# A change to a kernel

A Trainium2 kernel in raw Bass. Each change is traced through the code before it is run; then its result is given, and at the end why.

## The inputs

From the reference program:

~~~python
kernel_name = 'mk_conv_preact_d2_conv_nchw64_r2_4a0ae2'
~~~

The reference program's inputs, by name, type and shape:

~~~text
x: float32 [16, 32, 112, 112]
L1_conv_gn1_w: float32 [32]
L1_conv_gn1_b: float32 [32]
L1_conv_conv1_w: float32 [32, 33, 3, 3]
L1_conv_conv1_b: float32 [32]
L1_conv_gn2_w: float32 [32]
L1_conv_gn2_b: float32 [32]
L1_conv_conv2_w: float32 [32, 33, 3, 3]
L1_conv_conv2_b: float32 [32]
L1_conv_gn3_w: float32 [32]
L1_conv_gn3_b: float32 [32]
~~~

## The kernel

This version passes the check below. Parts that the changes do not touch are left out, as marked.

~~~python
from contextlib import ExitStack
import numpy as np
import concourse.bass as bass
from concourse import mybir
F32 = mybir.dt.float32
F16 = mybir.dt.float16
I32 = mybir.dt.int32
ALU = mybir.AluOpType
ACT = mybir.ActivationFunctionType
AX_X = mybir.AxisListType.X
RMAX = bass.bass_isa.ReduceOp.max
C = 32
H = 112
NA = H // 2
NB = NA + 1
PADA = NA + 2
PB = NB + 1
SLOTS = 2
STEPS = 6
DT = 1.0 / STEPS
EPS = 1e-5
BANKS = 5
TILES1 = [8] + [7] * 7
TILES2 = [8] * 7
PARTS_A = [14] * 4
PARTS_B = [14, 14, 14, 15]
NP = 4
CQ = C // 2
NBATCH = CQ // 4
PIECE = CQ * H * H // 128
Z1, Z2, Y, IZ, IY, X0 = range(6)
MID, FOUR, FIVE, LAST_MID, LAST = range(5)
STATS = {
    MID: [(Z1, 0), (Z1, 1), (X0, 0), (Z2, 0), (Y, 0), (Z2, 1), (Y, 1)],
    FOUR: [(Z1, 0), (Z1, 1), (Z2, 0), (Y, 0), (Z2, 1), (Y, 1), (IZ, 0)],
    FIVE: [(Z1, 0), (IZ, 1), (Z1, 1), (IY, 0), (Z2, 0), (IY, 1), (Z2, 1)],
    LAST_MID: [(Z1, 0), (Z1, 1), (Z2, 0), (Y, 0), (Z2, 1), (Y, 1)],
    LAST: [(Z1, 0), (Z1, 1), (Z2, 0), (Z2, 1)],
}
POSTS = {k: [e for e in v if e[0] != X0] for k, v in STATS.items()}
PRES = {MID: [(Z1, 0), (Z1, 1), (Z2, 0), (Z2, 1)],
        FOUR: [(Z1, 0), (Z1, 1), (Z2, 0), (IZ, 0), (Z2, 1)],
        FIVE: [(Z1, 0), (IZ, 1), (Z1, 1), (Z2, 0), (Z2, 1)],
        LAST_MID: [(Z1, 0), (Z1, 1), (Z2, 0), (Z2, 1)],
        LAST: [(Z1, 0), (Z1, 1), (Z2, 0), (Z2, 1)]}
START_PLAN = {(0, 1): (0,), (0, 2): (1,), (0, 5): (2,), (1, 2): (3,), (1, 4): (6,)}
NPOST = 4
NHALF_STEPS = 10
MEAN, E2, MS, ES, VAR, VE, RSTD, SC, BI = range(9)
G1, B1, G2, B2, G3, B3, CB1, CB2 = range(8)
LO_ROW = 32
def offsets(rows):
    return [sum(rows[:k]) for k in range(len(rows))]
def dct_matrix():
    k = np.arange(H)[:, None].astype(np.float64)
    m = np.arange(H)[None, :].astype(np.float64)
    d = np.cos(np.pi * (2.0 * m + 1.0) * k / (2.0 * H))
    scale = np.full((H, 1), np.sqrt(2.0 / H))
    scale[0, 0] = np.sqrt(1.0 / H)
    return (scale * d).astype(np.float32)
def constants():
    d = dct_matrix()
    dct = np.stack([d.T, d.T.reshape(H, NA, 2).transpose(0, 2, 1).reshape(H, H)], axis=1)
    p = np.arange(128)
    same = (p[:, None] % C == p[None, :] % C).astype(np.float32)
    mats = np.zeros((128, 3, 128), np.float32)
    mats[:, 0] = same / 4
    mats[:, 1] = same / (H * H)
    mats[:, 2] = 0.5 / H
    coef = np.zeros((128, 2, 4, 128), np.float32)
    for conv in range(2):
        for q in range(4):
            rx, ry = q // 2, q % 2
            top, left = (ry == 1, rx == 1) if conv == 0 else (ry == 0, rx == 0)
            for ky in range(3):
                for kx in range(3):
                    row = [0.0] * 8
                    if top and ky == 0:
                        row[0] = -1.0
                        row[1] = float(left and kx == 0)
                        row[2] = float(not left and kx == 2)
                    if not top and ky == 2:
                        row[3] = -1.0
                        row[4] = float(left and kx == 0)
                        row[5] = float(not left and kx == 2)
                    row[6] = -float(left and kx == 0)
                    row[7] = -float(not left and kx == 2)
                    coef[3 * ky + kx, conv, q, 0:8] = row
                    coef[3 * ky + kx, conv, q, LO_ROW:LO_ROW + 8] = row
    ind = np.zeros((128, RIM), np.float16)
    for n, at in ((NB, RIM1), (NA, RIM2)):
        for base in (0, LO_ROW):
            ind[base, at:at + n] = 1
            ind[base + 1, at] = 1
            ind[base + 2, at + n - 1] = 1
            ind[base + 3, at + n:at + 2 * n] = 1
            ind[base + 4, at + n] = 1
            ind[base + 5, at + 2 * n - 1] = 1
    for base in (0, LO_ROW):
        ind[base + 6, RIMC::2] = 1
        ind[base + 7, RIMC + 1::2] = 1
    return dct, mats, coef, ind
RIM1, RIM2, RIMC = 0, 2 * NB, 2 * NB + 2 * NA
RIM = RIMC + 16
def build(nc, x, wt, w0, par, dct_c, mats_c, coef_c, ind_c, x1d, yd, out):
    B = x.shape[0]
    GROUPS = B // SLOTS
    NHALF = 2 * B
    HALVES = 2 * SLOTS
    with ExitStack() as ctx:
        def sb(name, shape, dt=F32):
            return ctx.enter_context(nc.sbuf_tensor(name, shape, dt))
        def pb(name):
            return ctx.enter_context(nc.psum_tensor(name, [128, 512], F32))
        def sem(name):
            return ctx.enter_context(nc.semaphore(name))
        y = [sb(f"y{s}", [128, NA * NA]) for s in range(SLOTS)]
        z = [sb(f"z{s}", [128, (NB + 1) * NB]) for s in range(SLOTS)]
        ha = [sb(f"ha{s}", [128, 2, PADA * PADA], F16) for s in range(SLOTS)]
        hb = [sb(f"hb{s}", [128, 2, (NB + 1) * PB], F16) for s in range(SLOTS)]
        xa = [sb(f"xa{s}", [128, NA * NA]) for s in range(SLOTS)]
        bn = [sb(f"bnt{s}", [128, 10, 6]) for s in range(SLOTS)]
# ... lines 123 to 132 left out
        m0 = sb("m0", [H, 6, 2 * CQ])
        bn0b = sb("bn0b", [H, CQ, 6])
        m0b = sb("m0b", [H, 6, 2 * CQ])
        fin = sb("fin", [128, 3, PIECE])
        xsb = fin[:].rearrange("p a n -> p (a n)")[0:H, 0:CQ * H].rearrange("h (c w) -> h c w", c=CQ)
        xnb = fin[:].rearrange("p a n -> p (a n)")[0:H, CQ * H:2 * CQ * H].rearrange("h (c w) -> h c w", c=CQ)
        x1b = y[1][0:H, 0:CQ * H].rearrange("h (c r j) -> h c r j", c=CQ, r=2)
        FIRST, SECOND = (xs[:], xn[:], x1s[:], bn0[:], m0[:]), (xsb, xnb, x1b, bn0b[:], m0b[:])
        w1 = sb("w1", [128, 4, 2, 128], F16)
        w2 = sb("w2", [128, 4, 2, 128], F16)
        rim_w = sb("rim_w", [128, 2, STEPS, 128], F16)
        rim_i = sb("rim_i", [128, RIM], F16)
        cbias = sb("cbias", [128, 2, STEPS])
        dct = sb("dct", [H, 2, H])
        mats = sb("mats", [128, 3, 128])
        prm = sb("prm", [128, 8])
        gb = sb("gb", [128, 8])
        half = sb("half", [128, CQ])
        epsc = sb("epsc", [128, 2])
        last_shift = sb("last_shift", [128, SLOTS])
        bias_now = sb("bias_now", [128, 2])
        zero = sb("zero", [128, 1])
        ones = sb("ones", [128, 1])
        cps = [pb(f"cps{i}") for i in range(BANKS)]
        sps = pb("sps")
        tps = pb("tps")
        xps = pb("xps")
        setup_in = sem("setup_in")
        s_set = sem("s_set")
        s_max = sem("s_max")
        s_rimps = sem("s_rimps")
        set_done = sem("set_done")
        pool_set = sem("pool_set")
        tile_done = sem("tile_done")
        evac_done = sem("evac_done")
        bn_done = sem("bn_done")
        pre_done = sem("pre_done")
        stat_done = sem("stat_done")
        stat_read = sem("stat_read")
        post_done = sem("post_done")
        pow_done = sem("pow_done")
        r_done = sem("r_done")
        hi_done = sem("hi_done")
        lo_done = sem("lo_done")
        rim_zero = sem("rim_zero")
        sp_gate = sem("sp_gate")
        bias_set = sem("bias_set")
        dve_gate = sem("dve_gate")
        pool_gate = sem("pool_gate")
        pz = sem("pz")
        yup_done = sem("yup_done")
        sq_done = sem("sq_done")
        fin_done = sem("fin_done")
        y_out = [sem(f"y_out{s}") for s in range(SLOTS)]
        y_new = [sem(f"y_new{s}") for s in range(SLOTS)]
        xa_in = [sem(f"xa_in{s}") for s in range(SLOTS)]
        ibn_done = sem("ibn_done")
        y0_done = sem("y0_done")
        isq_done = sem("isq_done")
        shift_set = sem("shift_set")
        xs_in = sem("xs_in")
        xsb_in = sem("xsb_in")
        s_m0 = sem("s_m0")
        pow0 = sem("pow0")
        s_xn = sem("s_xn")
        s_xnb = sem("s_xnb")
        t_done = sem("t_done")
        ts_done = sem("ts_done")
        xp_done = sem("xp_done")
        x1_done = sem("x1_done")
        x1_out = sem("x1_out")
        x1b_out = sem("x1b_out")
        fin_in = sem("fin_in")
        add_done = sem("add_done")
        out_done = sem("out_done")
        x1_tail = sem("x1_tail")
        y_tail = [sem(f"y_tail{s}") for s in range(SLOTS)]
        add_tail = [sem(f"add_tail{s}") for s in range(SLOTS)]
        out_tail = sem("out_tail")
        def tiles_before(g, s):
            return 8 + 30 * (STEPS * g + s)
        def parts_before(g, s):
            return 2 * NP + 4 * NP * (STEPS * g + s)
        def events_before(table, first, g, s, kind):
            mid, four, five = (len(table[k]) for k in (MID, FOUR, FIVE))
            if kind in (LAST_MID, LAST):
                in_group = len(table[LAST_MID]) * s
            else:
                in_group = 4 * mid + four if kind == FIVE else mid * s
            return first + (4 * mid + four + five) * g + in_group
        def stats_before(g, s, kind):
            return events_before(STATS, HALVES + 2 * SLOTS, g, s, kind)
        def posts_before(g, s, kind):
            return events_before(POSTS, 2 * SLOTS, g, s, kind)
        def pres_before(g, s, kind):
            return events_before(PRES, SLOTS, g, s, kind)
        def first_place(n):
            return n - SLOTS
        def tail_sum(engine, slot, k):
            def piece(t, at=0):
                return t[:, at:at + PIECE]
            o = piece(z[slot], k * PIECE).rearrange("p (n j r) -> p n r j", j=NA, r=2)
            a = piece(xa[slot], k * PIECE).rearrange("p (n r j) -> p n r j", j=NA, r=2)
            b = tail_y(slot, k).rearrange("p (n r j) -> p n r j", j=NA, r=2)
            engine.tensor_tensor(o, a, b, ALU.add).then_inc(add_tail[slot], 1)
        def tail_y(slot, k):
            return fin[:, k, :] if slot == 0 else y[0][:, k * PIECE:(k + 1) * PIECE]
        x_half = x.rearrange("b (f c) h w -> (b f) h c w", f=2)
        x1_half = x1d.rearrange("b (f c) h r j -> (b f) h c (r j)", f=2)
# ... lines 242 to 244 left out
        def grid_a_in_dram(t, b, q):
            rx, ry = q // 2, q % 2
            v = t.rearrange("b c (i e) r j -> b e r c i j", e=2)
            if isinstance(b, int):
                return v[b, ry, rx]
            return v[bass.ds(b, 1), ry, rx].rearrange("b c i j -> (b c) i j")
        def col(t, slot, kind, k, n=1):
            return t[:, slot, kind, k:k + n]
        block = ctx.enter_context(nc.Block())
        @block.sync
        def _(sp):
            def setup_loads():
                for dst, src in ((prm, par), (mats, mats_c), (rim_i, ind_c)):
                    sp.dma_start(dst[:], src).then_inc(setup_in, 16)
                sp.dma_start(z[0][:, 0:2 * 9 * C], wt).then_inc(setup_in, 16)
                sp.dma_start(z[1][:, 0:256], w0).then_inc(setup_in, 16)
                sp.dma_start(z[1][:, 256:256 + 1024], coef_c).then_inc(setup_in, 16)
                sp.dma_start(dct[:], dct_c).then_inc(setup_in, 16)
            def load_half(index, n):
                sp.wait_ge(x1_done, NBATCH * n + 1)
                sp.dma_start(xs[:], x_half[bass.ds(index, 1)].rearrange("a h c w -> (a h) c w")).then_inc(xs_in, 16)
            def load_first(image, k):
                dst, arrived = ((xs[:], xs_in), (xsb, xsb_in))[k]
                sp.dma_start(dst, x_half[2 * image + k]).then_inc(arrived, 16)
            def store_first(image, k):
                src, left = ((x1s[:], x1_out), (x1b, x1b_out))[k]
                sp.dma_start(x1_half[2 * image + k], src.rearrange("h c r j -> h c (r j)")).then_inc(left, 16)
            def store_half(n):
                sp.wait_ge(x1_done, NBATCH * (n + 1) + 1)
                sp.dma_start(x1_half[bass.ds(n, 1)].rearrange("a h c w -> (a h) c w"),
                             x1s[:].rearrange("h c r j -> h c (r j)")).then_inc(x1_out, 16)
            def load_start(slot, b):
                for q in range(4):
                    sp.dma_start(xa[slot][q * C:(q + 1) * C, :].rearrange("c (i j) -> c i j", j=NA),
                                 grid_a_in_dram(x1d, b, q)).then_inc(xa_in[slot], 16)
            def new_state(slot, n):
                sp.wait_ge(y0_done, n)
                sp.dma_start(y[slot][:], xa[slot][:]).then_inc(y_new[slot], 16)
            def last_piece(g, n):
                at = bass.ds((n + NHALF - HALVES) % NHALF, 1)
                sp.wait_ge(out_done, 16 * n + 16)
                sp.sem_inc(sp_gate, 1)
                sp.wait_ge(isq_done, SLOTS * (g + 1) + 1)
                sp.dma_start(fin[:, 0, :], x1_piece[at].rearrange("a p n -> (a p) n")).then_inc(fin_in, 16)
                sp.dma_start(fin[:, 1, :], y_piece[at].rearrange("a p n -> (a p) n")).then_inc(fin_in, 16)
                sp.wait_ge(add_done, n + 2)
                sp.dma_start(out_piece[at].rearrange("a p n -> (a p) n"),
                             fin[:, 2, :]).then_inc(out_done, 16)
            sp.sem_inc(out_done, 16 * (HALVES + 1))
            sp.sem_inc(fin_in, 32 * HALVES)
            sp.sem_inc(x1_out, 16)
            load_first(0, 0)
            load_first(0, 1)
# ... lines 298 to 310 left out
            def store_state(g, slot):
                sp.wait_ge(fin_done, 2 * (SLOTS * g + slot + 1))
                for q in range(4):
                    sp.dma_start(grid_a_in_dram(yd, g * SLOTS + slot, q),
                                 y[slot][q * C:(q + 1) * C, :].rearrange("c (i j) -> c i j", j=NA)
                                 ).then_inc(y_out[slot], 16)
            LG = GROUPS - 1
            with sp.Fori(0, LG) as g:
# ... lines 319 to 326 left out
                for slot in range(SLOTS):
                    store_state(g, slot)
                    sp.wait_ge(y_out[slot], 64 * g + 64)
                    sp.sem_inc(sp_gate, 1)
                    new_state(slot, SLOTS * (g + 1) + slot + 1)
            with sp.Fori(0, HALVES) as s:
# ... lines 333 to 340 left out
            def state_back(slot):
                sp.wait_ge(y_out[slot], 64 * GROUPS)
                for k in range(2):
                    sp.dma_start(tail_y(slot, k), y_piece[LG * HALVES + 2 * slot + k]).then_inc(y_tail[slot], 16)
            def results(slot):
                for k in range(2):
                    sp.wait_ge(add_tail[slot], k + 1)
                    sp.dma_start(out_piece[LG * HALVES + 2 * slot + k], z[slot][:, k * PIECE:(k + 1) * PIECE]
                                 ).then_inc(out_tail, 16)
# ... lines 350 to 361 left out
        def _(pool):
            def rsqrt(slot, kind, n):
                pool.wait_ge(post_done, NPOST * n + 2)
                nc.gpsimd.tensor_tensor(col(small, slot, kind, RSTD), col(small, slot, kind, VE),
                                        half[:, 0:1], ALU.pow).then_inc(pow_done, 1)
            def zero_rim(slot, lo, rim, own):
                v = hb[slot][:].rearrange("p l (i j) -> p l i j", j=PB)
                for k, (r0, rows) in enumerate(zip(offsets(PARTS_B), PARTS_B)):
                    part, first, last = slice(r0, r0 + rows), slice(0, 1), slice(NB - 1, NB)
                    places = [(0, 64, part, first), (64, 128, part, last)]
                    if k == 0:
                        places += [(0, 32, first, slice(0, NB)), (64, 96, first, slice(0, NB))]
                    if k == NP - 1:
                        places += [(32, 64, last, slice(0, NB)), (96, 128, last, slice(0, NB))]
                    pool.wait_ge(lo_done, lo + k + 1)
                    pool.sem_inc(pool_gate, 1)
                    for m, (p0, p1, ri, rj) in enumerate(places):
                        ins = nc.gpsimd.memset(v[p0:p1, :, ri, rj], 0.0)
                        if m < len(places) - 1:
                            ins.then_inc(pz, 1)
                            own = own + 1
                            pool.wait_ge(pz, own)
                        else:
                            ins.then_inc(rim_zero, 1)
                            pool.wait_ge(rim_zero, rim + k + 1)
                        pool.sem_inc(pool_gate, 1)
            def per_channel(v):
                return v.rearrange("p (c o) -> p c o", o=1).broadcast_to([H, CQ, H])
            def half_rsqrt(n, m):
                pool.wait_ge(s_m0, NHALF_STEPS * (n + 1))
                nc.gpsimd.tensor_tensor(m[:, 4, 0:CQ], m[:, 3, CQ:2 * CQ], half[0:H, :], ALU.pow).then_inc(pow0, 1)
            def centre_half():
                nc.gpsimd.tensor_tensor(xn[:], xs[:], per_channel(m0[:, 2, 0:CQ]), ALU.subtract).then_inc(s_xn, 1)
            def scale_half(n):
                pool.wait_ge(s_xn, 2 * first_place(n) + 1)
                pool.wait_ge(pow0, n + 1)
                nc.gpsimd.tensor_tensor(xn[:], xn[:], per_channel(m0[:, 4, 0:CQ]), ALU.mult).then_inc(s_xn, 1)
            def last_add(n):
                pool.wait_ge(fin_in, 32 * n + 32)
                o = fin[:, 2, :].rearrange("p (n j r) -> p n r j", j=NA, r=2)
                a = fin[:, 0, :].rearrange("p (n r j) -> p n r j", j=NA, r=2)
                b = fin[:, 1, :].rearrange("p (n r j) -> p n r j", j=NA, r=2)
                nc.gpsimd.tensor_tensor(o, a, b, ALU.add).then_inc(add_done, 1)
            def setup():
                for slot in range(SLOTS):
                    pool.memset(z[slot][:, NB * NB:], 0.0).then_inc(pool_set, 1)
                    pool.memset(ha[slot][:], 0.0).then_inc(pool_set, 1)
                pool.wait_ge(s_max, 1)
                for conv in range(2):
                    nc.gpsimd.partition_all_reduce(epsc[:, conv:conv + 1], small[:, 0, conv, 0:1], 128, RMAX
                                                   ).then_inc(pool_set, 1)
            pool.memset(half[:], -0.5).then_inc(pool_set, 1)
            pool.wait_ge(pool_set, 1)
            pool.sem_inc(add_done, HALVES + 1)
            for image in range(SLOTS):
                half_rsqrt(2 * image, m0)
# ... lines 418 to 424 left out
            for slot in range(SLOTS):
                rsqrt(slot, IZ, 2 * slot)
                rsqrt(slot, IY, 2 * slot + 1)
            PZ = 8
            def step(g, s, kind):
                lo, rim = parts_before(g, s), 2 * NP * (STEPS * g + s)
                own = 2 * PZ * (STEPS * g + s)
                first = posts_before(g, s, kind)
                for n, (what, slot) in enumerate(POSTS[kind]):
                    rsqrt(slot, what, first + n)
                    if what == Z1:
                        zero_rim(slot, lo + NP * slot, rim + NP * slot, own + PZ * slot)
                    if kind == MID and (what, slot) == (Z2, 0):
                        half_rsqrt(HALVES * (g + 1) + s, m0)
                        centre_half()
                    if kind == MID and (what, slot) == (Y, 0):
                        scale_half(HALVES * (g + 1) + s)
                if kind == MID:
                    with pool.If(g > 0):
                        last_add(g * HALVES + s)
# ... lines 445 to 459 left out
        def _(act):
            def set_bias(conv, t, n):
                src = cbias[:, conv, t:t + 1] if isinstance(t, int) else cbias[:, conv, bass.ds(t, 1)]
                nc.scalar.activation(bias_now[:, conv:conv + 1], src, ACT.Identity).then_inc(bias_set, 1)
                act.wait_ge(bias_set, n + 1)
            def evacuate(slot, conv, k, i, n):
                rows = (TILES1, TILES2)[conv]
                width = (NB, NA)[conv]
                r0, r = offsets(rows)[k], rows[k]
                act.wait_ge(tile_done, n + i + 1)
                nc.scalar.activation(z[slot][:, r0 * width:(r0 + r) * width], cps[i % BANKS][:, 0:r * width],
                                     ACT.Identity, bias=bias_now[:, conv:conv + 1]).then_inc(evac_done, 1)
            def activate(slot, kind, k):
                if kind == Z1:
                    lo = offsets(PARTS_B)[k] * NB
                    n = PARTS_B[k] * NB
                else:
                    lo = offsets(PARTS_A)[k] * NA
                    n = PARTS_A[k] * NA
                src = {Z1: z, Y: y, IY: xa}[kind][slot]
                nc.scalar.activation(z[slot][:, lo:lo + n], src[:, lo:lo + n], ACT.Relu,
                                     bias=col(small, slot, kind, BI), scale=col(small, slot, kind, SC)
                                     ).then_inc(r_done, 1)
            def start_state(slot, n, post):
                act.wait_ge(post_done, post)
                nc.scalar.activation(xa[slot][:], xa[slot][:], ACT.Identity, bias=col(small, slot, IZ, BI),
                                     scale=col(small, slot, IZ, SC), accum_out=isum[:, slot, 0:1]
                                     ).then_inc(y0_done, 1)
            def start_squares(slot, n, adds=None):
                act.wait_ge(y0_done, n + 1)
                act.wait_ge(isq_done, n + 1)
                unread = z[1][:, 0:NA * NA]
                if adds is not None:
                    act.wait_ge(add_done, adds)
                    unread = fin[:, 0:2, :].rearrange("p a n -> p (a n)")
                nc.scalar.activation(unread, xa[slot][:], ACT.Square,
                                     accum_out=isum[:, slot, 1:2]).then_inc(isq_done, 1)
            def batch_copy(b, n):
                act.wait_ge(t_done, n + 1)
                nc.scalar.copy(ts[:, b % 2, :, :].rearrange("p c k -> p (c k)"), tps[0:H, 0:4 * H]
                               ).then_inc(ts_done, 1)
# ... lines 501 to 524 left out
                def posted(what, slot):
                    return NPOST * (posts_before(g, s, kind) + POSTS[kind].index((what, slot)) + 1)
                def final_state(slot, k):
                    act.wait_ge(yup_done, yup + NP * slot + 2 * k + 2)
                    act.wait_ge(post_done, posted(Z2, slot))
                    lo, m = k * NA * NA // 2, NA * NA // 2
                    nc.scalar.activation(y[slot][:, lo:lo + m], y[slot][:, lo:lo + m], ACT.Identity,
                                         bias=last_shift[:, slot:slot + 1]).then_inc(fin_done, 1)
# ... lines 533 to 592 left out
        def _(dve):
            chain = [0]
            def link(ins):
                chain[0] += 1
                ins.then_inc(s_set, 1)
                dve.wait_ge(s_set, chain[0])
            def go(ins):
                chain[0] += 1
                ins.then_inc(s_set, 1)
            def settled():
                dve.wait_ge(s_set, chain[0])
# ... lines 604 to 687 left out
            def finish_setup():
                for slot in range(SLOTS):
                    go(nc.vector.tensor_copy(shift[:, slot:slot + 1], gb[:, 5:6]))
                settled()
                nc.vector.tensor_copy(epsc[:], gb[:, 6:8]).then_inc(set_done, 1)
            def power_of_two(v, fl, inv):
                link(nc.vector.tensor_scalar(v, v, 1e-18, 1e18, ALU.max, ALU.min))
                link(nc.vector.tensor_scalar(fl.bitcast(I32), v.bitcast(I32), 0x7F800000, None, ALU.bitwise_and))
                link(nc.vector.tensor_scalar(inv.bitcast(I32), fl.bitcast(I32), -1.0, float(254 << 23),
                                             ALU.mult, ALU.add))
            def tile_stats(slot, conv, k, n):
                dve.wait_ge(evac_done, n + 1)
                if conv == 1:
                    r0, r = offsets(TILES2)[k], TILES2[k]
# ... lines 702 to 712 left out
                if k == 7:
                    nc.vector.bn_stats(bn[slot][0:32, 8, :], v[0:32, NB - 1, 1:NB])
                    nc.vector.bn_stats(bn[slot][64:96, 8, :], v[64:96, NB - 1, 0:NB - 1])
                    nc.vector.bn_stats(bn[slot][64:128, 9, :], v[64:128, 1:NB - 1, 0])
                    nc.vector.bn_stats(bn[slot][0:64, 9, :], v[0:64, 1:NB - 1, NB - 1]).then_inc(bn_done, 1)
            def pre(slot, kind, groups, n):
                src = (bni if kind == IZ else bn)[slot]
                dve.sem_inc(dve_gate, 1)
                nc.vector.bn_aggr(col(small, slot, kind, MEAN, 2), src[:, 0:groups, :].rearrange("p a b -> p (a b)")
                                  ).then_inc(pre_done, 1)
                dve.wait_ge(pre_done, 2 * n + 1)
                nc.vector.scalar_tensor_tensor(out=col(small, slot, kind, E2), in0=col(small, slot, kind, MEAN),
                                               scalar=col(small, slot, kind, MEAN), in1=col(small, slot, kind, E2),
                                               op0=ALU.mult, op1=ALU.add).then_inc(pre_done, 1)
            def post(slot, kind, ev, n, last=False, meanwhile=None):
                done = NPOST * n
                eps = {Z1: gb[:, 6:7], Z2: gb[:, 7:8]}.get(kind, EPS)
# ... lines 730 to 743 left out
                nc.vector.scalar_tensor_tensor(out=col(small, slot, kind, VAR), in0=col(small, slot, kind, MS),
                                               scalar=col(small, slot, kind, MS), in1=col(small, slot, kind, ES),
                                               op0=ALU.mult, op1=ALU.subtract, reverse1=True).then_inc(post_done, 1)
                dve.wait_ge(post_done, done + 1)
                nc.vector.tensor_scalar(col(small, slot, kind, VE), col(small, slot, kind, VAR), 0.0, eps,
# ... lines 749 to 755 left out
                nc.vector.scalar_tensor_tensor(out=bias, in0=col(small, slot, kind, MS),
                                               scalar=col(small, slot, kind, SC), in1=beta,
                                               op0=ALU.mult, op1=ALU.subtract, reverse1=True).then_inc(post_done, 1)
                if kind == Z2:
                    dve.wait_ge(post_done, done + NPOST)
            def split(slot, grid_b, k, n, halves=(0, 1)):
# ... lines 762 to 774 left out
                if 1 in halves:
                    dve.wait_ge(hi_done, n + k + 1)
                    nc.vector.tensor_tensor(v[:, 1], src, v[:, 0], ALU.subtract).then_inc(lo_done, 1)
            def euler(slot, k, last):
                lo, m = offsets(PARTS_A)[k] * NA, PARTS_A[k] * NA
                acc = {} if last else {"accum_out": ysum[:, slot, k, 0:1]}
                nc.vector.scalar_tensor_tensor(out=y[slot][:, lo:lo + m], in0=z[slot][:, lo:lo + m],
                                               scalar=col(small, slot, Z2, SC), in1=y[slot][:, lo:lo + m],
                                               op0=ALU.mult, op1=ALU.add, **acc).then_inc(yup_done, 1)
            def start_stats(slot, n, tiles):
                if tiles[0] == 0:
                    dve.wait_ge(xa_in[slot], 64 * n + 64)
                for k in tiles:
                    ins = nc.vector.bn_stats(bni[slot][:, k, :], xa[slot][:, k * 448:(k + 1) * 448])
                if tiles[-1] == 6:
                    ins.then_inc(ibn_done, 1)
            def half_stats(channels, buffers=FIRST):
                src, _, _, bn0, _ = buffers
                for c in channels:
                    ins = nc.vector.bn_stats(bn0[:, c, :], src[:, c, :])
                if channels[-1] == CQ - 1:
                    ins.then_inc(s_m0, 1)
# ... lines 797 to 824 left out
            def half_add(b, n, buffers=FIRST):
                dve.wait_ge(xp_done, n + 1)
                xs, _, x1s = buffers[:3]
                xv = xs[:, 4 * b:4 * b + 4, :].rearrange("p c (j r) -> p c r j", r=2)
                nc.vector.tensor_tensor(x1s[:, 4 * b:4 * b + 4], xps[0:H, 0:4 * H].rearrange(
                    "p (c r j) -> p c r j", c=4, r=2), xv, ALU.add).then_inc(x1_done, 1)
            dve.sem_inc(x1_done, 1)
            dve.sem_inc(stat_read, 1)
            go(nc.vector.memset(zero[:], 0.0))
            go(nc.vector.memset(ones[:], 1.0))
# ... lines 835 to 859 left out
            dve.wait_ge(ibn_done, 1)
            pre(0, IZ, 7, 0)
            post(0, IZ, HALVES, 0)
            finish_setup()
            post(0, IY, HALVES + 1, 1)
            for k in range(NP):
                split(0, False, k, 0)
            for k in range(8):
                tile_stats(0, 0, k, k)
                if k == 3:
                    start_stats(1, 0, range(7))
                    dve.wait_ge(ibn_done, 2)
                    pre(1, IZ, 7, 1)
                    post(1, IZ, HALVES + 2, 2)
            post(1, IY, HALVES + 3, 3)
            for k in range(NP - 1):
                split(1, False, k, NP)
            def step(g, s, kind):
                n = tiles_before(g, s) - 8
                parts = parts_before(g, s)
                bns = 1 + 4 * (STEPS * g + s)
                hn = HALVES * (g + 1) + s
                def pre_of(what, slot, groups):
                    pre(slot, what, groups, pres_before(g, s, kind) + PRES[kind].index((what, slot)))
                def post_of(what, slot, last=False, meanwhile=None):
                    post(slot, what, stats_before(g, s, kind) + STATS[kind].index((what, slot)),
                         posts_before(g, s, kind) + POSTS[kind].index((what, slot)), last, meanwhile)
                i = 8
                for phase, (slot, other, conv) in enumerate(((1, 0, 0), (0, 1, 1))):
                    dve.wait_ge(bn_done, bns + phase)
                    pre_of(Z1, other, 10)
                    for k in range(len((TILES1, TILES2)[conv])):
                        tile_stats(slot, conv, k, n + i)
                        i += 1
                        if k == 0:
                            if phase == 0:
                                post_of(Z1, other, meanwhile=lambda: split(1, False, 3, parts - NP, (0,)))
                                split(1, False, 3, parts - NP, (1,))
                            elif kind == MID:
                                post_of(Z1, other, meanwhile=lambda: half_stats(range(12, CQ)))
                            else:
                                post_of(Z1, other)
                        if 1 <= k <= 4:
                            split(other, True, k - 1, parts + NP * phase)
                        if kind == MID and phase == 0 and 2 <= k <= 7:
                            if k == 2:
# ... lines 906 to 913 left out
                        if kind == FIVE and phase == 0 and k == 1:
                            dve.wait_ge(ibn_done, SLOTS * (g + 1) + 2)
                            pre_of(IZ, 1, 7)
                        if kind == FIVE and phase == 0 and k == 7:
                            post_of(IZ, 1)
                        if kind == FIVE and phase == 1 and k == 5:
                            post_of(IY, 0)
                held, first = (2, (0, 1)) if kind == MID else (3, (0,))
                for phase, (slot, other, conv) in enumerate(((1, 0, 1), (0, 1, 0))):
                    dve.wait_ge(bn_done, bns + 2 + phase)
                    pre_of(Z2, other, 7)
                    if kind == LAST and phase == 1:
                        post_of(Z2, 1, True)
                        for part in range(NP):
                            euler(1, part, True)
                        break
                    state = parts + 2 * NP + NP * phase
                    for k in range(len((TILES1, TILES2)[conv])):
                        if kind == MID and phase == 1 and 3 <= k < 3 + NBATCH:
                            if k == 3:
# ... lines 934 to 937 left out
                        if k == 0:
                            post_of(Z2, other, kind in (FIVE, LAST),
                                    meanwhile=(lambda: split(0, False, held, state - NP, first)) if phase == 1 else
                                    (lambda: start_stats(0, g + 1, (4, 5))) if kind == FOUR else None)
                            if kind == FIVE:
                                nc.vector.tensor_copy(shift[:, other:other + 1], gb[:, 5:6]).then_inc(shift_set, 1)
                                dve.wait_ge(shift_set, SLOTS * g + phase + 1)
                            dve.wait_ge(y_new[other], 16 * (g + 1))
                        if phase == 1 and k == 2 and held == 2:
                            split(0, False, 3, state - NP)
                        if k == 0:
                            for part in range(NP):
                                euler(other, part, kind in (FIVE, LAST))
                                if phase == 1 and part == 1 and kind != MID:
                                    split(0, False, held, state - NP, (1,))
                        if kind == FOUR and phase == 0 and k == 4:
                            dve.wait_ge(ibn_done, SLOTS * (g + 1) + 1)
                            pre_of(IZ, 0, 7)
                        if kind in (MID, LAST_MID) and k == 3:
                            post_of(Y, other)
                        if kind == FOUR and k == 3:
                            part = ((6,), (4, 5))[phase]
                            post_of(Y, other, meanwhile=lambda: start_stats(phase, g + 1, part))
                        if kind == FIVE and phase == 0 and k == 4:
                            post_of(IY, 1)
                        if kind == FOUR and phase == 1 and k == 6:
                            post_of(IZ, 0, meanwhile=lambda: split(1, False, 2, state))
                        elif kind != LAST and 4 <= k <= (5 + phase if kind == MID else 6):
                            split(other, False, k - 4, state)
                        if kind == FOUR and (phase, k) in START_PLAN:
                            start_stats(1, g + 1, START_PLAN[phase, k])
            with dve.Fori(0, GROUPS - 1) as g:
# ... lines 970 to 972 left out
                step(g, 5, FIVE)
            with dve.Fori(0, STEPS - 1) as s:
                step(GROUPS - 1, s, LAST_MID)
            step(GROUPS - 1, 5, LAST)
# ... lines 977 to 981 left out
        def _(pe):
            def rim_tables():
                pe.wait_ge(setup_in, 16 * 7)
                coef = z[1][:, 256:1280].rearrange("p (v q r) -> p v q r", v=2, q=4)
                w0v = z[1][:, 0:256].rearrange("p (v n) -> p v n", v=2)
                pe.wait_ge(s_set, 2)
                for conv in range(2):
                    for q in range(4):
                        pe.matmul(cps[conv][:, q * C:(q + 1) * C], coef[:, conv, q, :],
                                  w0v[:, conv, q * C:(q + 1) * C], start=True, stop=True)
                    last = pe.matmul(cps[2 + conv][:, 0:1], w0v[:, conv, :], ones[:, 0:1], start=True, stop=True)
                last.then_inc(s_rimps, 1)
            def conv_tile(slot, conv, k, i, t, between):
                rows = (TILES1, TILES2)[conv]
                r0, r = offsets(rows)[k], rows[k]
                width = (NB, NA)[conv]
                pitch = (PADA, PB)[conv]
                w = (w1, w2)[conv]
                h = (ha, hb)[conv][slot][:].rearrange("p l (i j) -> p l i j", j=pitch)
                ps = cps[i % BANKS][:, 0:r * width].rearrange("p (i j) -> p i j", j=width)
                products = [(tap, wl, hl) for wl, hl in ((0, 0), (0, 1), (1, 0)) for tap in range(4)]
                def product(n):
                    tap, wl, hl = products[n]
                    a, b = tap // 2, tap % 2
                    return pe.matmul(ps, w[:, tap, wl, :], h[:, hl, r0 + a:r0 + a + r, b:b + width],
                                     start=(n == 0), stop=(n == len(products) - 1))
                for m in range(len(products) - 1):
                    if (k, m) in between:
                        between[k, m]()
                    product(m)
                rw = rim_w[:, conv, t, :] if isinstance(t, int) else \
                    rim_w[:, conv, bass.ds(t, 1), :].rearrange("p a n -> p (a n)")
                at = (RIM1, RIM2)[conv]
                if k == 0:
                    pe.matmul(ps[:, 0, :], rw, rim_i[:, at:at + width], start=False, stop=False)
                if k == len(rows) - 1:
                    pe.matmul(ps[:, r - 1, :], rw, rim_i[:, at + width:at + 2 * width], start=False, stop=False)
                pe.matmul(ps[:, :, 0:width:width - 1], rw,
                          rim_i[:, RIMC:RIMC + 2 * r].rearrange("p (i j) -> p i j", j=2),
                          start=False, stop=False)
                product(len(products) - 1).then_inc(tile_done, 1)
            def needs(conv, k):
                rows = (TILES1, TILES2)[conv]
                parts = (PARTS_A, PARTS_B)[conv]
                last = offsets(rows)[k] + rows[k] + (0 if conv == 0 else 1)
                last = min(last, sum(parts))
                return next(p + 1 for p in range(NP) if offsets(parts)[p] + parts[p] >= last)
            def tile(slot, conv, k, i, n, t, ready, base, between=()):
                if k == 0 or needs(conv, k) > needs(conv, k - 1):
                    pe.wait_ge(ready, base + needs(conv, k))
                if not (isinstance(n, int) and n + i < BANKS):
                    pe.wait_ge(evac_done, n + i - BANKS + 1)
                conv_tile(slot, conv, k, i, t, between)
            def statistics(slot, kind, ev, wait, value):
                pe.wait_ge(stat_read, ev + 1)
                pe.wait_ge(wait, value)
                if kind in (Z1, Z2, IZ):
                    last = pe.matmul(sps[:, 0:2], mats[:, 0, :], col(small, slot, kind, MEAN, 2),
                                     start=True, stop=True)
                elif kind == IY:
                    last = pe.matmul(sps[:, 0:2], mats[:, 1, :], isum[:, slot, :], start=True, stop=True)
                else:
                    last = pe.matmul(sps[:, 0:2 * NP], mats[:, 1, :],
                                     ysum[:, slot].rearrange("p k n -> p (k n)"), start=True, stop=True)
                last.then_inc(stat_done, 1)
            def half_mean(n, ev, m0=m0):
                pe.wait_ge(stat_read, ev + 1)
                pe.wait_ge(s_m0, NHALF_STEPS * n + 7)
                pe.matmul(sps[0:H, 0:2 * CQ], mats[0:H, 2, 0:H], m0[:, 0, :], start=True, stop=True
                          ).then_inc(stat_done, 1)
            def dct_rows(b, n, xn=xn):
                pe.wait_ge(ts_done, n + 1)
                for c in range(4):
                    last = pe.matmul(tps[0:H, c * H:(c + 1) * H], xn[:, 4 * b + c, :], dct[:, 0, :],
                                     start=True, stop=True)
                last.then_inc(t_done, 1)
            def dct_columns(b, n):
                pe.wait_ge(ts_done, n + 2)
                pe.wait_ge(x1_done, n + 1)
                for c in range(4):
                    last = pe.matmul(xps[0:H, c * H:(c + 1) * H], ts[:, b % 2, c, :], dct[:, 1, :],
                                     start=True, stop=True)
                last.then_inc(xp_done, 1)
            def rows_of(b, hn):
                if b == 0:
                    pe.wait_ge(s_xn, 2 * first_place(hn) + 2)
                dct_rows(b, NBATCH * hn + b)
            rim_tables()
            for image in range(SLOTS):
                half_mean(2 * image, 2 * image)
                half_mean(2 * image + 1, 2 * image + 1, m0b)
                for k, (ready, src) in enumerate(((s_xn, xn), (s_xnb, xnb))):
                    n = NBATCH * (2 * image + k)
                    pe.wait_ge(ready, 2 * image + 2)
                    dct_rows(0, n, src)
                    for b in range(NBATCH):
                        if b < NBATCH - 1:
                            dct_rows(b + 1, n + b + 1, src)
                        dct_columns(b, n + b)
            statistics(0, IZ, HALVES, pre_done, 2)
            statistics(0, IY, HALVES + 1, isq_done, 2)
            pe.wait_ge(set_done, 1)
            for k in range(8):
                tile(0, 0, k, k, 0, 0, lo_done, 0,
                     {(6, 0): lambda: statistics(1, IZ, HALVES + 2, pre_done, 4)})
            statistics(1, IY, HALVES + 3, isq_done, 3)
            def step(g, s, kind):
                n = tiles_before(g, s) - 8
                parts = parts_before(g, s)
                rim = 2 * NP * (STEPS * g + s)
                sq = 2 * NP * (5 * g + s)
                hn = HALVES * (g + 1) + s
                def statistics_of(what, slot):
                    if what in (Z1, Z2, IZ):
                        wait, value = pre_done, 2 * (pres_before(g, s, kind) + PRES[kind].index((what, slot)) + 1)
                    elif what == IY:
                        wait, value = isq_done, SLOTS * (g + 1) + slot + 2
                    else:
                        wait, value = sq_done, sq + NP * (slot + 1)
                    statistics(slot, what, stats_before(g, s, kind) + STATS[kind].index((what, slot)), wait, value)
                def among(*places):
                    return {(k, m): (lambda e=event: statistics_of(*e)) for k, m, event in places}
                i = 8
                between = among((2, {MID: 1, FOUR: 1, FIVE: 10}.get(kind, 6), (Z1, 0)))
                if kind == FIVE:
                    between.update(among((7, 0, (IZ, 1))))
                for k in range(8):
                    tile(1, 0, k, i, n, s, lo_done, parts - NP, between)
                    i += 1
                between = among((2, 0, (Z1, 1)) if kind == FIVE else (1, 9, (Z1, 1)))
                if kind == MID:
                    between[5, 6] = lambda: half_mean(hn, stats_before(g, s, kind) + STATS[MID].index((X0, 0)))
                if kind == FIVE:
                    between.update(among((5, 0, (IY, 0))))
                for k in range(7):
                    tile(0, 1, k, i, n, s, rim_zero, rim, between)
                    i += 1
                between = among((1, 9 if kind == FIVE else 3, (Z2, 0)))
                if kind not in (FIVE, LAST):
                    between.update(among((4, 9, (Y, 0))))
                elif kind == FIVE:
                    between.update(among((4, 0, (IY, 1))))
                for k in range(7):
                    tile(1, 1, k, i, n, s, rim_zero, rim + NP, between)
                    i += 1
                if kind == LAST:
                    statistics_of(Z2, 1)
                    return
                between = among((1, 3, (Z2, 1)) if kind == MID else (2, 0, (Z2, 1)))
                if kind != FIVE:
                    between.update(among((4, 2, (Y, 1)) if kind == MID else (5, 8, (Y, 1))))
                if kind == FOUR:
                    between.update(among((6, 3, (IZ, 0))))
                if kind == MID:
                    for b in range(NBATCH):
                        between[2 + b, 0] = lambda b=b: rows_of(b, hn)
                        between[3 + b, 9] = lambda b=b: dct_columns(b, NBATCH * hn + b)
                for k in range(8):
                    tile(0, 0, k, i, n, s + 1 if kind != FIVE else 0, lo_done, parts + 2 * NP, between)
                    i += 1
            with pe.Fori(0, GROUPS - 1) as g:
                with pe.Fori(0, HALVES) as s:
                    step(g, s, MID)
                step(g, 4, FOUR)
                step(g, 5, FIVE)
            with pe.Fori(0, STEPS - 1) as s:
                step(GROUPS - 1, s, LAST_MID)
            step(GROUPS - 1, 5, LAST)
def kernel(**inputs):
    import numpy as _np
    import concourse.bacc as _bacc
    from concourse import mybir as _mybir
    from concourse.bass_utils import run_bass_kernel_spmd as _run
    pre = "L1_conv_"
    x = _np.ascontiguousarray(inputs["x"])
    w = [_np.transpose(inputs[pre + f"conv{k}_w"], (1, 2, 3, 0)) for k in (1, 2)]
    wt = _np.concatenate([_np.tile(v[1:].reshape(C, 9 * C), (4, 1)) for v in w], axis=1)
    w0 = _np.zeros((128, 256), _np.float32)
    w0[0:9] = _np.concatenate([_np.tile(v[0].reshape(9, C), (1, 4)) for v in w], axis=1)
    par = _np.tile(_np.stack([inputs[pre + k] for k in (
        "gn1_w", "gn1_b", "gn2_w", "gn2_b", "gn3_w", "gn3_b", "conv1_b", "conv2_b")], axis=1), (4, 1))
    dct, mats, coef, ind = constants()
    arrays = {"x": x, "wt": wt, "w0": w0, "par": par, "dct": dct, "mats": mats,
              "coef": coef.reshape(128, 1024), "ind": ind}
    nc = _bacc.Bacc("TRN2", target_bir_lowering=False, num_devices=1)
    feed, aps = {}, []
    for name, a in arrays.items():
        a = _np.ascontiguousarray(a)
        feed[f"in_{name}_dram"] = a
        aps.append(nc.dram_tensor(f"in_{name}_dram", a.shape, _mybir.dt.from_np(a.dtype), kind="ExternalInput").ap())
    B = x.shape[0]
    x1d = nc.dram_tensor("x1_dram", (B, C, H, 2, NA), _mybir.dt.float32, kind="Internal").ap()
    yd = nc.dram_tensor("y_dram", (B, C, H, 2, NA), _mybir.dt.float32, kind="Internal").ap()
    out = nc.dram_tensor("out_0_dram", x.shape, _mybir.dt.float32, kind="ExternalOutput").ap()
    build(nc, *aps, x1d, yd, out)
    r = _run(nc, [feed], core_ids=[0])
    return r.results[0]["out_0_dram"]
~~~

## The check

Each version is built for the chip and then run in the instruction-level simulator with its race detector on. The run must end, and the outputs must be finite and agree with the reference within bounds. A version can fail by a data race, a semaphore race, a deadlock, NaN or inf, wrong values, a read of memory that it has not written, or a refusal by the build. The simulator fills memory that was never written with NaN and refuses most reads of bytes that still belong to an earlier tile. The race detector takes semaphore waits and drains, with what follows from them, as order. Queue order serves between TensorE's matmuls and transposes, except in the row-tile case below; on another engine it does not order a compute instruction's write after an earlier compute instruction's read, whatever the distance. It also counts as data races, when nothing orders them, two engines on one PSUM bank and 32-partition quadrant, reads included; two matmuls from different row tiles of one tiling mode into one bank and quadrant; and two Pool instructions in which different Q7 cores both read or both write the same 16 partitions, the cores being counted from each operand's start partition. A wait on an engine's compute instruction covers its earlier compute instructions. Most reads of SBUF or PSUM bytes last written under another tensor's name are refused, padding included.

## Change 1, to the kernel above

~~~diff
--- before.py
+++ after.py
@@ -175,6 +175,8 @@
         hi_done = sem("hi_done")
         lo_done = sem("lo_done")
         rim_zero = sem("rim_zero")
+        pe_gate = sem("pe_gate")
+        quarters_done = sem("quarters_done")
         sp_gate = sem("sp_gate")
         bias_set = sem("bias_set")
         dve_gate = sem("dve_gate")
@@ -1032,6 +1034,60 @@
                 if not (isinstance(n, int) and n + i < BANKS):
                     pe.wait_ge(evac_done, n + i - BANKS + 1)
                 conv_tile(slot, conv, k, i, t, between)
+            def quarter_pair(slot, k, i, n, t, ready, base, pairs, between=()):
+                first = needs(0, k - 1) if k else 0
+                if needs(0, k + 1) > first:
+                    pe.wait_ge(ready, base + needs(0, k + 1))
+                if not (isinstance(n, int) and n + i + 1 < BANKS):
+                    pe.wait_ge(evac_done, n + i + 1 - BANKS + 1)
+                pe.sem_inc(pe_gate, 1)
+                h = ha[slot][:].rearrange("p l (i j) -> p l i j", j=PADA)
+                rw = rim_w[:, 0, t, :] if isinstance(t, int) else \
+                    rim_w[:, 0, bass.ds(t, 1), :].rearrange("p a n -> p (a n)")
+                r0 = [offsets(TILES1)[k + d] for d in range(2)]
+                rows = [TILES1[k + d] for d in range(2)]
+                ps = [cps[(i + d) % BANKS][:, 0:rows[d] * NB].rearrange("p (i j) -> p i j", j=NB) for d in range(2)]
+                parts = [slice(0, 64), slice(64, 128)]
+                products = [(wl, hl) for wl, hl in ((0, 0), (0, 1), (1, 0))]
+                def quarter(d, ix, ox, n):
+                    taps = [(a, b) for a in range(2) for b in range(2) if 0 <= 2 * b + ix - ox < 3]
+                    wl, hl = products[n // len(taps)]
+                    a, b = taps[n % len(taps)]
+                    return pe.matmul(ps[d][parts[ox]], w1[parts[ix], 2 * a + b, wl, parts[ox]],
+                                     h[parts[ix], hl, r0[d] + a:r0[d] + a + rows[d], b:b + NB],
+                                     start=(ix == ox and n == 0 and d == 0) or (ix != ox and n == 0 and d == 1),
+                                     stop=False)
+                def rims(d):
+                    if k + d == 0:
+                        pe.matmul(ps[d][:, 0, :], rw, rim_i[:, RIM1:RIM1 + NB], start=False, stop=False)
+                    if k + d == len(TILES1) - 1:
+                        pe.matmul(ps[d][:, rows[d] - 1, :], rw, rim_i[:, RIM1 + NB:RIM1 + 2 * NB],
+                                  start=False, stop=False)
+                    return pe.matmul(ps[d][:, :, 0:NB:NB - 1], rw,
+                                     rim_i[:, RIMC:RIMC + 2 * rows[d]].rearrange("p (i j) -> p i j", j=2),
+                                     start=False, stop=True)
+                for d in range(2):
+                    for m in range(12):
+                        if (k + d, m) in between:
+                            between[k + d, m]()
+                        if d == 1 and m == 0:
+                            pe.wait_ge(quarters_done, 2 * pairs + 1)
+                            pe.sem_inc(pe_gate, 1)
+                        quarter(d, 0, 0, m)
+                        same = quarter(d, 1, 1, m)
+                        if d == 0 and m == 11:
+                            same.then_inc(quarters_done, 1)
+                        if d == 1 and m == 4:
+                            pe.wait_ge(quarters_done, 2 * pairs + 2)
+                            pe.sem_inc(pe_gate, 1)
+                        c = m - 4 * d
+                        if 0 <= c < 6:
+                            quarter(1 - d, 1, 0, c)
+                            cross = quarter(1 - d, 0, 1, c)
+                            if d == 0 and c == 5:
+                                cross.then_inc(quarters_done, 1)
+                rims(0).then_inc(tile_done, 1)
+                rims(1).then_inc(tile_done, 1)
             def statistics(slot, kind, ev, wait, value):
                 pe.wait_ge(stat_read, ev + 1)
                 pe.wait_ge(wait, value)
@@ -1081,9 +1137,9 @@
             statistics(0, IZ, HALVES, pre_done, 2)
             statistics(0, IY, HALVES + 1, isq_done, 2)
             pe.wait_ge(set_done, 1)
-            for k in range(8):
-                tile(0, 0, k, k, 0, 0, lo_done, 0,
-                     {(6, 0): lambda: statistics(1, IZ, HALVES + 2, pre_done, 4)})
+            for k in range(0, 8, 2):
+                quarter_pair(0, k, k, 0, 0, lo_done, 0, k // 2,
+                             {(6, 0): lambda: statistics(1, IZ, HALVES + 2, pre_done, 4)})
             statistics(1, IY, HALVES + 3, isq_done, 3)
             def step(g, s, kind):
                 n = tiles_before(g, s) - 8
@@ -1105,9 +1161,9 @@
                 between = among((2, {MID: 1, FOUR: 1, FIVE: 10}.get(kind, 6), (Z1, 0)))
                 if kind == FIVE:
                     between.update(among((7, 0, (IZ, 1))))
-                for k in range(8):
-                    tile(1, 0, k, i, n, s, lo_done, parts - NP, between)
-                    i += 1
+                for k in range(0, 8, 2):
+                    quarter_pair(1, k, i, n, s, lo_done, parts - NP, 4 + 8 * (STEPS * g + s) + k // 2, between)
+                    i += 2
                 between = among((2, 0, (Z1, 1)) if kind == FIVE else (1, 9, (Z1, 1)))
                 if kind == MID:
                     between[5, 6] = lambda: half_mean(hn, stats_before(g, s, kind) + STATS[MID].index((X0, 0)))
@@ -1136,9 +1192,10 @@
                     for b in range(NBATCH):
                         between[2 + b, 0] = lambda b=b: rows_of(b, hn)
                         between[3 + b, 9] = lambda b=b: dct_columns(b, NBATCH * hn + b)
-                for k in range(8):
-                    tile(0, 0, k, i, n, s + 1 if kind != FIVE else 0, lo_done, parts + 2 * NP, between)
-                    i += 1
+                for k in range(0, 8, 2):
+                    quarter_pair(0, k, i, n, s + 1 if kind != FIVE else 0, lo_done, parts + 2 * NP,
+                                 8 + 8 * (STEPS * g + s) + k // 2, between)
+                    i += 2
             with pe.Fori(0, GROUPS - 1) as g:
                 with pe.Fori(0, HALVES) as s:
                     step(g, s, MID)
~~~

### Trace

1. The diff in order.
   - Hunk 1: two new semaphores, `pe_gate` and `quarters_done`.
   - Hunk 2: `quarter_pair` does two conv-1 tiles together. It makes 64x64 quarter matmuls from `w1` and `ha` into banks `cps[i%5]` and `cps[(i+1)%5]`, then the rim matmuls from `rim_w`/`rim_i`, then two `tile_done` increments.
   - Hunk 3: the setup tiles of slot 0 become pairs 0..3.
   - Hunk 4: slot 1 conv-1 tiles of a step become pairs, `i += 2`.
   - Hunk 5: the same for slot 0's next conv-1 tiles.

2. Are any products lost or duplicated? `taps` keeps b with `0 <= 2*b+ix-ox < 3`.
   - ix==ox gives columns 0 and 2, so 4 taps, 12 products for m=0..11.
   - ix=1, ox=0 gives 1 (3 is out), so b=0, 2 taps, 6 products for c=0..5.
   - ix=0, ox=1 gives b=1, also 6.
   
   Is the dropped block really zero in `w1`? `place_weights` is not printed, but the geometry decides it. Input column is 2(j+b-1)+ix because `ha` has one pad column. Output column is 2j+ox-1, because `zero_rim` clears the first column of partitions 0-63 and the last of 64-127. So kx = 2b+ix-ox, and the dropped taps have no kernel entry. Nothing is lost.

3. Written bits. `start` is true for same quarters with d=0, n=0 and for cross quarters with d=1, n=0. Trip d=0, m=0: (0,0) starts bank 0 on partitions 0-63 and (1,1) starts it on 64-127. Then `quarter(1,1,0,0)` and `quarter(1,0,1,0)` start bank 1 on 0-63 and 64-127. Each start clears one bank on its own two quadrants, and covers all `rows*57` columns. At d=1 the same quarters into bank 1 and the cross quarters into bank 0 have no start, so they add. No start falls on an open group. The PSUM page of the Trainium skill says the clear covers the bank times the written quadrants, which fits. `stop=True` comes only on the rim, and that page says `last_mm` has no observable effect.

4. Row tiles in one bank and quadrant. During d=0, bank 0 quadrants 0-1 get row tile 0 and quadrants 2-3 row tile 1; bank 1 quadrants 0-1 get row tile 1 and 2-3 row tile 0. No quadrant has two row tiles. At d=1, m=0 row tile 0 enters bank 1 quadrants 0-1, after the cross writes of row tile 1. Is that ordered? `pe.wait_ge(quarters_done, 2 * pairs + 1)` precedes it, met by the cross of d=0, m=5. At d=1, m=4 row tile 1 enters bank 0 quadrants 0-1; `2 * pairs + 2` waits for d=0, m=11. The incremented matmul is the second of its two, and a wait covers earlier ones, so its partner is covered.

5. Can the increments arrive reversed, so that the first wait is met by the m=11 matmul? They come from row tiles 0 and 1. The TensorE page of the Trainium skill states that MATMULs start and complete in program order, concurrent tiles included. The m=5 increment is therefore first.

6. Counts. Setup pairs 0..3 bring `quarters_done` to 8. Step 0 uses 4..7 then 8..11; step 1 starts at 4+8=12. LAST returns after its slot 1 pairs and needs no more. First wait of pair 4 is 9, after 8 increments. The counts hold through `Fori`.

7. Rims. `rims(0)` and `rims(1)` use 128 rows, a different tiling mode from the 64-row quarters, so queue order on TensorE serves. The last increments sit on full-width matmuls, after every quarter, and a wait on them covers those. Evacuation of bank 0 can overlap `rims(1)`, which is in another bank.

8. Bank reuse. The pair waits `evac_done >= n+i-3`. Tile i+1 reuses the bank of tile i-4, whose evacuation is number n+i-3. In setup, pair k=4 waits 1, tile 0 evacuated; k=6 waits 3. Correct.

9. `ha` readiness. `needs(0,k)` is 1,2,2,3,3,4,4,4. Pairs wait for 2, 3, 4 and then nothing more, since `first` is already 4. Slot 1 has splits 0-2 before its step. Split 3 follows `post_of(Z1, 0)` at DVE k=0, whose statistics sit at (2,·) in the pair needing only 3. Slot 0 in MID has parts 0,1 from phase 0, part 2 in the k=0 post and part 3 at k=2, before pair (4,5) needs 4. Other kinds have 0-2 earlier and part 3 at k=0.

10. `tile_done` of an even tile now comes after events placed in the odd tile. Does an event wait on something behind that evacuation?
    - MID (Z2,1) at (1,3): `pre_of` comes before tile 0 on DVE. Clear.
    - FIVE (IZ,1) at (7,0): `pre_of` at k=1, inside finished pair 0. Clear.
    - Setup (6,0): `pre(1, IZ...)` at k=3, tiles 0-3 finished. Clear.
    - FOUR (IZ,0) at (6,3): pre was in phase 0, and the preceding post (Y,1) is at k=3. Clear.
    - MID columns: `dct_columns(2)` at (5,9) waits for add 1, at DVE k=4. The add block opens that trip, ahead of the `k == 0` post, so it appears to precede tile 4's statistics; lines 934-937 are left out.
    - `rows_of(1)` at (3,0) and `dct_columns(0)` at (3,9) wait for copy 0, and `rows_of(3)` at (5,0) for copy 2. With each copy ahead of evacuation of tile 2+b the chain moves: copy 0, evacuate 2, copy 1, evacuate 3, copy 2, evacuate 4.
    - (Y,1) at (5,8) needs the last square before evacuation of tile 4. MID already needs it at (4,2), which suggests that order.
    
    ACT's `step` is left out, so its copies and squares stay undecided.

11. Operand legality. Start partitions 0 and 64 match row and column tiles, K=64, at most 8*57=456 output columns, inside one bank. `w1`, `ha` and `rim_w` are those the old tile read. No SBUF is added.

12. Weighing. No printed line shows a fault. The riskiest new access is row tile 0 writing bank i+1 where row tile 1 has written; the `2 * pairs + 1` wait closes it. The leftover risk is a deadlock from ACT's unseen order against the delayed `tile_done`. A pass is expected.

Verdict before the run: it passes the check (chance of passing: 73 in 100).

### Result

The version passed the check. It also gave the right result on a Trainium2 chip.

## Why change 1 passed

A near version failed with a data race:

~~~text
PsumBankConflict: PSUM bank conflict (core 0): PE WRITE(cps1) and the earlier PE WRITE(cps1) both use PSUM bank 1, partitions 0-31, and nothing orders them: the earlier instruction is PE instruction #167 and engine PE is only synchronized with PE instructions through #144. PSUM collision: two Tensor Engine matmuls from different row tiles (stationary operands at SBUF partitions 64 and 0, tiling mode 64x64) write the same PSUM bank quadrant (partitions 0-63 and 0-63) without ordering. The PE array runs different row tiles of one tiling mode concurrently; on trn2 this is NRT error 1004 (PSUM_COLLISION) at 4 or more fp32 columns per matmul and silently wrong sums at 1-2 columns.
[cut]
~~~

From that version to this one (the hunks that bear on the fault; 5 others are left out):

~~~diff
--- before.py
+++ after.py
@@ -176,4 +176,6 @@
         lo_done = sem("lo_done")
         rim_zero = sem("rim_zero")
+        pe_gate = sem("pe_gate")
+        quarters_done = sem("quarters_done")
         sp_gate = sem("sp_gate")
         bias_set = sem("bias_set")
@@ -1068,9 +1071,20 @@
                         if (k + d, m) in between:
                             between[k + d, m]()
+                        if d == 1 and m == 0:
+                            pe.wait_ge(quarters_done, 2 * pairs + 1)
+                            pe.sem_inc(pe_gate, 1)
                         quarter(d, 0, 0, m)
-                        quarter(d, 1, 1, m)
-                        if m < 6:
-                            quarter(1 - d, 1, 0, m)
-                            quarter(1 - d, 0, 1, m)
+                        same = quarter(d, 1, 1, m)
+                        if d == 0 and m == 11:
+                            same.then_inc(quarters_done, 1)
+                        if d == 1 and m == 4:
+                            pe.wait_ge(quarters_done, 2 * pairs + 2)
+                            pe.sem_inc(pe_gate, 1)
+                        c = m - 4 * d
+                        if 0 <= c < 6:
+                            quarter(1 - d, 1, 0, c)
+                            cross = quarter(1 - d, 0, 1, c)
+                            if d == 0 and c == 5:
+                                cross.then_inc(quarters_done, 1)
                 rims(0).then_inc(tile_done, 1)
                 rims(1).then_inc(tile_done, 1)
~~~

The weak place is the change of row tile inside one bank quadrant. In the first half of a pair, `quarter(1 - d, 1, 0, c)` writes the second bank's partitions 0-63 from stationary rows 64-127. At `d == 1`, `quarter(d, 0, 0, m)` writes the same quadrants from rows 0-63. The first bank swaps the other way when its cross quarters begin. The PSUM page supplies the deciding rule: different row tiles may not access one bank at the same time, and software must order them. The checker counts this per quadrant.

`pe.wait_ge(quarters_done, 2 * pairs + 1)` holds back the first swap until the cross matmul of m=5 is complete. `2 * pairs + 2`, at m=4, holds back the second until the same-quarter matmul of m=11 is complete. `c = m - 4 * d` moves the second half's cross quarters behind that later wait.

The near version used `if m < 6:` in both halves and had no wait. Its message gives cps1, partitions 0-63, stationary partitions 64 and 0, PE ordered only through #144 while the earlier write is #167. The likely pair is `quarter(1 - d, 1, 0, m)` at `d == 0` and `quarter(d, 0, 0, m)` at `d == 1`. Its first-bank swap lacked a wait too; the message does not name that one.

The trace in hindsight. The forecast was right. Step 4 decided it, with step 5 closing the order of the two increments; step 12 names the same access that the near version's message reports. 

Recounted: 12 same and 6 cross products; `needs` 1,2,2,3,3,4,4,4; evacuation waits 1 and 3 for setup pairs k=4 and k=6; first wait of pair 4 is 9 after 8 increments; 456 columns.

Step 2 inferred the zero blocks from geometry, since `place_weights` is left out; the correct values agree with it. Step 10 rested on ACT's left-out `step` and on lines 934-937. The run's end settles that the unseen order causes no deadlock in the configuration checked.

To carry over. When a matmul is cut into row tiles, list for each PSUM bank and quadrant which row tile writes it and when that changes; each change within one tiling mode needs an explicit drain or a wait that covers the earlier row tile's last write there, with the count checked across pairs and steps.
